# A change to a kernel

A Trainium2 kernel in raw Bass. Each change is traced through the code before it is run; then its result is given, and at the end why.

## The inputs

From the reference program:

~~~python
kernel_name = 'mk_decoder_postln_d1_seqx_r4_5ae26f'
~~~

The reference program's inputs, by name, type and shape:

~~~text
x: float32 [16, 112, 256]
ctx_768: float32 [16, 375, 192]
L0_attn_Wq: float32 [256, 256]
L0_attn_Wk: float32 [256, 64]
L0_attn_Wv: float32 [256, 64]
L0_attn_Wo: float32 [256, 256]
L0_xattn_Wq: float32 [256, 1024]
L0_xattn_Wk: float32 [192, 1024]
L0_xattn_Wv: float32 [192, 1024]
L0_xattn_Wout: float32 [1024, 256]
L0_xattn_bout: float32 [256]
L0_ffn_W1: float32 [1024, 256]
L0_ffn_b1: float32 [1024]
L0_ffn_W2: float32 [256, 1024]
L0_ffn_b2: float32 [256]
~~~

## The kernel

This version passes the check below. Parts that the changes do not touch are left out, as marked.

~~~python
from contextlib import ExitStack
import concourse.bass as bass
from concourse import mybir
F32 = mybir.dt.float32
F16 = mybir.dt.float16
ALU = mybir.AluOpType
ACT = mybir.ActivationFunctionType
AX = mybir.AxisListType
P = 128
NB, T, D = 16, 112, 256
NT = NB * T
NH_S, NG, DH_S = 16, 4, 16
# ... lines 13 to 15 left out
NKEY = NB * SC
NH, DH = 8, 128
INNER = NH * DH
# ... lines 19 to 21 left out
NKT = -(-NKEY // P)
LAST_KEYS = NKEY - (NKT - 1) * P
NKP = NKT * P
GT = 4
NGRP = -(-NKT // GT)
QB = 256
NQB = NT // QB
QT = QB // P
KC = GT * P
QC = 448
NQC = NT // QC
VW = 2 * DH + 1
OW = DH + 1
SIM_SCALE = 1.5 * DH ** -0.5
LIFT = 5.545177444479562 / SIM_SCALE
WA_Q, WA_K, WA_V = 0, NJ * P, NJ * P + P
WA_N = WA_V + NG * DH_S
CH = 1000
W12 = D * FF // P
WP = W12 // 4
# ... lines 42 to 50 stand in the diff
        SBUF = nc.sbuf_usable_end // 32 * 32 - base
        top.enter_context(nc.sbuf_tensor("slab", [P, SBUF // 4], F32))
        def at(off, name, shape, dt):
            return nc.alloc_sbuf_tensor_at(name, shape, dt, offset=base + off)
        def sem(name):
            return top.enter_context(nc.semaphore(name))
        def credit(eng, s, n):
# ... lines 58 to 73 stand in the diff
        ident = at(14336, "ident", [P, P], F32)
        ident16 = at(14848, "ident16", [P, P], F16)
        stats = at(15104, "stats", [T, NB, 6], F32)
        meanvar = at(15488, "meanvar", [T, NB, 2], F32)
        rstd = at(15616, "rstd", [T, NB], F32)
        b1s = at(15680, "b1s", [P, FF // P], F32)
        ctx_hi, ctx_lo, ctx_s = [at(CTX + i * NKP * 2, n, [P, NKP], F16)
                                 for i, n in enumerate(("ctx_hi", "ctx_lo", "ctx_s"))]
        w32 = at(CTX, "w32", [P, 2 * W12], F32)
# ... lines 83 to 95 stand in the diff
        res2 = at(KREG, "res2", [T, NB, D], F32)
        o_part = o_dram[:, 0:NH * OW]
# ... lines 98 to 103 stand in the diff
            n = [0]
            def run(ins):
                n[0] += 1
                ins.then_inc(s, 1)
                eng.wait_ge(s, n[0])
            return run
        class LayerNorm:
            def __init__(self, tag, first_bank, resid, norm_buf):
                self.bank, self.resid, self.norm_buf = first_bank, resid, norm_buf
                self.agg, self.sq, self.n, self.t, self.hi, self.lo, self.cp = [
                    sem(tag + n) for n in ("agg", "sqrt", "norm", "tr", "hi", "lo", "copy")]
# ... lines 115 to 125 left out
            def normalise(self, v, b, r):
                v.wait_ge(self.cp, b + 1)
                v.wait_ge(self.t, b + 1)
                v.tensor_scalar(self.norm_buf[r], self.resid[:, b, :], meanvar[:, b, 0:1],
                                rstd[:, bass.ds(b, 1)], ALU.subtract, ALU.mult).then_inc(self.n, 1)
# ... lines 131 to 133 left out
            def transpose(self, pe, b, r):
                pe.wait_ge(self.n, b + 1)
                pe.wait_ge(self.lo, b + 1)
# ... lines 137 to 140 left out
            def high(self, a, b, r):
                a.wait_ge(self.t, b + 3)
                a.activation(yT_hi[:, :, bass.ds(b * T, T)],
                             psum[:, self.bank + r, 0:2 * T].rearrange("p (k t) -> p k t", k=2),
                             ACT.Copy).then_inc(self.hi, 1)
            def low(self, v, b, r):
                v.wait_ge(self.hi, b + 1)
                v.tensor_tensor(yT_lo[:, :, bass.ds(b * T, T)],
                                psum[:, self.bank + r, 0:2 * T].rearrange("p (k t) -> p k t", k=2),
                                yT_hi[:, :, bass.ds(b * T, T)], ALU.subtract).then_inc(self.lo, 1)
# ... lines 151 to 171 left out
        s_x, s_wa, s_wo, s_res = sem("a_x"), sem("a_wa"), sem("a_wo"), sem("a_res")
        s_xh, s_xs = sem("a_xh"), sem("a_xs")
        s_stage = [sem(f"a_stage{r}") for r in range(2)]
        s_staged = sem("a_staged")
        s_const, s_g, s_prep, s_split = sem("a_const"), sem("a_g"), sem("a_prep"), sem("a_split")
        s_pj, s_ph, s_pl = sem("a_pj"), sem("a_ph"), sem("a_pl")
        (s_s, s_mx, s_sub, s_exp, s_T, s_ptc, s_av, s_rd, s_nrm, s_at, s_atc, s_wop, s_add, s_bn) = [
            sem("a_" + n) for n in ("s", "mx", "sub", "exp", "T", "ptc", "av", "rd", "nrm", "at",
                                    "atc", "wop", "add", "bn")]
        def halves(n, src):
            return [(lambda st: st[:, 0, 0:n], src[0:P]), (lambda st: st[0:64, 1, 0:n], src[P:CD]),
                    (lambda st: st[64:P, 1, 0:n], src[P:CD])]
        tasks = [[(lambda st: st[:, :, 0:INNER], Wq.rearrange("(k p) n -> p k n", p=P))],
                 halves(INNER, Wk), halves(INNER, Wv)]
        tasks += [halves(CH, ctxT[:, c * CH:(c + 1) * CH]) for c in range(NKEY // CH)]
        with nc.Block() as block:
            @block.sync
            def _(sp):
                sp.dma_start(x32[:, :, :], xT.rearrange("(k p) t -> p k t", p=P)).then_inc(s_x, 16)
                sp.dma_start(wa32[:, :, :], WA.rearrange("(k p) n -> p k n", p=P)).then_inc(s_wa, 16)
                sp.dma_start(wo32[:, :, :], Wo.rearrange("(k p) n -> p k n", p=P)).then_inc(s_wo, 16)
                sp.dma_start(res[:, :, :], x.rearrange("(b t) d -> t b d", t=T)).then_inc(s_res, 16)
                sp.dma_start(bout_b[:, :], bout.unsqueeze(0).broadcast_to([T, D])).then_inc(s_bias, 16)
                sp.dma_start(b1s[:, :], b1).then_inc(s_bias, 16)
                for i, task in enumerate(tasks):
                    if i >= 2:
# ... lines 198 to 203 stand in the diff
                run(g.memset(ident[:, :], 0.0))
                g.affine_select(out=ident[:, :], in_=ident[:, :], compare_op=ALU.not_equal, fill=1.0,
                                base=0, pattern=[[-1, P]], channel_multiplier=1).then_inc(s_const, 1)
                g.wait_ge(s_const, 1)
                run(g.tensor_copy(ident16[:, :], ident[:, :]))
# ... lines 209 to 216 stand in the diff
                    loaded[i % 2] += 16 * len(task)
                    g.wait_ge(s_stage[i % 2], loaded[i % 2])
# ... lines 219 to 233 stand in the diff
                        hi, lo, s = [t[:, c0:c0 + CH] for t in (ctx_hi, ctx_lo, ctx_s)]
                        run(g.tensor_copy(hi, st[:, 0, 0:CH]))
                        run(g.tensor_tensor(lo, st[:, 0, 0:CH], hi, ALU.subtract))
                        run(g.tensor_copy(s, st[:, 1, 0:CH]))
                        s_low = ctx_s[64:P, c0:c0 + CH]
                        run(g.tensor_tensor(s_low, st[64:P, 1, 0:CH], s_low, ALU.subtract))
                    if i == 3:
                        for t in (ctx_hi, ctx_lo, ctx_s):
                            run(g.tensor_copy(t[:, NKEY:NKP], t[:, 0:NKP - NKEY]))
                    g.sem_inc(s_staged, 1)
            @block.tensor
            def _(pe):
                pe.wait_ge(s_split, 2)
                with pe.Fori(0, NQC) as c:
                    cols = bass.ds(c * QC, QC)
# ... lines 249 to 268 left out
                def scores(b, r):
                    u = b * 2 + r
                    pe.wait_ge(s_sub, u + 1)
                    tok = bass.ds(b * T, T)
                    for jj in range(2):
                        j = 2 * r + jj
                        for n, (q, k) in enumerate(((q_hi, kb_hi), (q_hi, kb_lo), (q_lo, kb_hi))):
                            mm = pe.matmul(psum[0:T, j, 0:NG * T].rearrange("p (g t) -> p g t", g=NG),
                                           lhsT=q[:, j, tok], rhs=k[:, :, tok],
                                           start=(n == 0), stop=(n == 2))
                    mm.then_inc(s_s, 1)
# ... lines 280 to 335 left out
            def _(a):
                a.wait_ge(s_wa, 16)
                a.activation(wa_hi[:, :, :], wa32[:, :, :], ACT.Copy, scale=WSCALE).then_inc(s_split, 1)
                with a.Fori(0, NQC) as c:
                    cols = bass.ds(c * QC, QC)
# ... lines 341 to 383 left out
            def _(v):
                v.memset(kb_hi[:, :, :].bitcast(F32), 0.0).then_inc(s_prep, 1)
                def split_x(c):
                    cols = slice(c * QC, (c + 1) * QC)
                    v.tensor_copy(yT_hi[:, :, cols], x32[:, :, cols]).then_inc(s_xh, 1)
                    v.wait_ge(s_xh, c + 1)
                    v.tensor_tensor(yT_lo[:, :, cols], x32[:, :, cols], yT_hi[:, :, cols],
                                    ALU.subtract).then_inc(s_xs, 1)
# ... lines 392 to 394 left out
                v.scalar_tensor_tensor(wa_lo[:, :, :], wa32[:, :, :], WSCALE, wa_hi[:, :, :],
                                       ALU.mult, ALU.subtract).then_inc(s_split, 1)
# ... lines 397 to 400 left out
                with v.Fori(0, NQC) as c:
                    cols = bass.ds(c * QC, QC)
                    for j in range(NJ):
                        v.wait_ge(s_ph, c * 8 + j + 1)
                        v.scalar_tensor_tensor(q_lo[:, j, cols], psum[:, j, 0:QC], 1 / WSCALE,
                                               q_hi[:, j, cols], ALU.mult, ALU.subtract).then_inc(s_pl, 1)
                    for g in range(NG):
                        rows32 = slice(g * DPAD, (g + 1) * DPAD)
                        v.wait_ge(s_ph, c * 8 + NJ + g + 1)
                        v.scalar_tensor_tensor(kb_lo[rows32, g, cols], psum[rows32, NJ, 0:QC], 1 / WSCALE,
                                               kb_hi[rows32, g, cols], ALU.mult,
                                               ALU.subtract).then_inc(s_pl, 1)
# ... lines 413 to 416 left out
                def shift(b, r):
# ... lines 418 to 424 left out
                    for c in range(2):
                        ins = v.tensor_tensor(
# ... lines 427 to 429 left out
                    ins.then_inc(s_sub, 1)
                def normalise(b, r):
# ... lines 432 to 438 left out
                    for jj in range(2):
                        ins = v.tensor_tensor(
                            heads[:, 2 * r + jj, :, :], av[:, 4 * jj:4 * jj + 4, 0:DH_S],
                            rden[:, 4 * jj:4 * jj + 4].unsqueeze(2).broadcast_to([T, 4, DH_S]), ALU.mult)
                    ins.then_inc(s_nrm, 1)
# ... lines 444 to 465 left out
                batch(0, first=True)
                with v.Fori(1, NB - 1) as b:
                    batch(b)
                batch(NB - 1, last=True)
                normalise(NB - 1, 1)
# ... lines 471 to 477 stand in the diff
        e_hi = [at(EREG + i * 2048, f"e_hi{i}", [P, GT * QB], F16) for i in range(NEH)]
        e_lo = [at(EREG + (NEH + i) * 2048, f"e_lo{i}", [P, GT * QB], F16) for i in range(NEL)]
# ... lines 480 to 487 stand in the diff
                                     for i, n in enumerate(("scale", "above_of", "below_of"))]
        o_buf = at(SMALL + 160, "o_buf", [P, QT, OW], F32)
        (s_qk, s_kept, s_max, s_sub, s_hi, s_exp, s_cast, s_lo, s_av, s_fold2, s_fold, s_bc, s_ohi, s_oev, s_od,
         s_init) = [
            sem("b_" + n) for n in ("qk", "kept", "max", "sub", "hi", "exp", "cast", "lo", "av", "fold2", "fold",
                                    "bc", "ohi", "oev", "od", "init")]
        s_side, s_half, s_free = sem("b_side"), sem("b_half"), sem("b_free")
        s_w, s_abs, s_t, s_tern = sem("b_w"), sem("b_abs"), sem("b_t"), sem("b_ternary")
        s_wh, s_wl = sem("b_wout_hi"), sem("b_wout_lo")
        ln = LayerNorm("ln1_", 0, res, [t[0:T, :] for t in rows])
        st_full, st_hi, st_free = sem("st_full"), sem("st_hi"), sem("st_free")
        ST_BANKS = 6
        side16 = psum[:, 7, 0:QB // 2].bitcast(F16)
        def tiles_of(s):
            return NKT % GT if s == LAST_S else GT
        def cols_of(s):
# ... lines 504 to 509 stand in the diff
                return ("v", s - 8, 0) if s >= 8 else None
            if s == MAX_S + 1:
                return ("t", 0, h) if n + 1 < NBLK else None
            if s == 10:
# ... lines 514 to 532 stand in the diff
        def start(eng, task, norm_first, norm_second):
            for c in range(4):
                for half in range(2):
                    for r in range(2):
                        norm_first(c * 4 + 2 * half + r, r)
                    for x in range(2 - half):
                        task(c * 3 + 2 * half + x)
                    for r in range(2):
                        norm_second(c * 4 + 2 * half + r, r)
            for n in range(2):
                task(NGRP + n)
# ... lines 544 to 620 stand in the diff
                    pe.wait_ge(s_free, number)
                    for t in range(QT):
                        mm = pe.transpose(side16[:, t * P:(t + 1) * P], fold[:, t * P:(t + 1) * P], ident16[:, :])
                    mm.then_inc(s_side, 1)
                def spread(n, n_at, number):
                    pe.wait_ge(s_free, number + 1)
                    if n >= 0:
                        pe.wait_ge(s_sub, n_at * NGRP + NGRP)
# ... lines 629 to 631 left out
                                       start=True, stop=True)
                    mm.then_inc(s_bc, 1)
                def step(n, s, past=0):
                    n_at = n + past * NQB
                    number = side_number(n, s) + past * HEAD_SIDES
# ... lines 637 to 654 stand in the diff
                        transposes(n_at, number)
                def blocks(first, last, past=0):
                    for n in range(first, last):
                        for s in range(NGRP):
                            step(n, s, past)
# ... lines 660 to 666 stand in the diff
                with pe.Fori(0, NH // 2 - 2) as pairs:
                    blocks(2 * NQB, 4 * NQB, pairs * 2)
                blocks((NH - 2) * NQB, NBLK - 1)
                for s in range(NGRP):
                    step(NBLK - 1, s)
                    if s == 6:
                        pe.wait_ge(s_free, side_number(NBLK, 0))
# ... lines 674 to 677 left out
            def _(a):
                def keep_scores(f):
                    s = f % NGRP
                    a.wait_ge(s_qk, f + 1)
                    if f >= SLOTS:
                        a.wait_ge(s_lo, f - SLOTS + 1)
# ... lines 684 to 689 left out
                def exp_half(f):
                    n = cols_of(f % NGRP)
                    a.wait_ge(s_sub, f + 1)
                    if f >= NEH:
                        a.wait_ge(s_av, f - NEH + 1)
                    a.activation(e_hi[f % NEH][:, 0:n], ring[:, f % SLOTS, 0:n], ACT.Exp,
                                 scale=SIM_SCALE).then_inc(s_hi, 1)
                def exp_full(f):
                    slot = ring[:, f % SLOTS, 0:cols_of(f % NGRP)]
                    a.wait_ge(s_sub, f + 1)
                    if f % 2 == 0:
# ... lines 701 to 707 stand in the diff
                    elif what == "k":
                        cols = slice(index * KC, index * KC + tiles_of(index) * P)
# ... lines 710 to 716 stand in the diff
                    a.wait_ge(s_av, n * NGRP + NGRP)
                    if n > 0:
                        a.wait_ge(s_od, n * 16)
                    a.activation(o_buf[:, :, :], psum[:, 4:6, 0:OW], ACT.Copy).then_inc(s_ohi, 1)
                def start_task(number):
                    what, index = START[number]
                    a.wait_ge(st_full, number + 1)
                    bank = 2 + number % ST_BANKS
                    if what == "q":
                        dst, src = q_hi[:, index, :], psum[:, bank, 0:QB]
                    else:
                        n = tiles_of(index) * P
                        dst, src = k_hi[:, index * KC:index * KC + n], psum[:, bank, 0:n]
                    a.activation(dst, src, ACT.Copy, scale=1 / WSCALE).then_inc(st_hi, 1)
                ln.roots(a)
                start(a, start_task, lambda b, r: None, lambda b, r: ln.high(a, b, r))
                number = 0
                for f, n, s in steps():
# ... lines 735 to 743 left out
                    task = side_of(n, s)
# ... lines 745 to 750 left out
                    if n == NBLK - 1 and s < 4:
                        if s == 0:
                            a.wait_ge(s_wout, 16)
                        part = slice(2 * s, 2 * s + 2)
                        a.activation(wout_hi[:, part, :], wout32[:, part, :], ACT.Copy,
                                     scale=WSCALE).then_inc(s_wh, 1)
                store_output(NBLK - 1)
            @block.vector
            def _(v):
                def low_part(dst_hi, dst_lo, src):
                    return v.scalar_tensor_tensor(dst_lo, src, 1 / WSCALE, dst_hi, ALU.mult, ALU.subtract)
                def running_max(f):
                    s = f % NGRP
                    n = cols_of(s)
                    v.wait_ge(s_kept, f + 1)
                    if s == 0:
                        if f:
                            v.wait_ge(s_fold, f // NGRP)
                        ins = v.tensor_copy(run_max[:, :], pair(f))
                    else:
                        v.wait_ge(s_max, f)
                        ins = v.tensor_tensor(run_max[:, 0:n], pair(f)[:, 0:n], run_max[:, 0:n], ALU.max)
# ... lines 773 to 782 stand in the diff
                                    ALU.max).then_inc(s_free, 1)
                def subtract(f):
                    n, s = f // NGRP, f % NGRP
                    t = tiles_of(s)
                    slot = ring[:, f % SLOTS, 0:t * QB].rearrange("p (i q) -> p i q", i=t)
                    v.wait_ge(s_bc, n + 1)
                    v.scalar_tensor_tensor(slot, slot, LIFT, psum[:, 6, 0:QB].unsqueeze(1).broadcast_to([P, t, QB]),
                                           ALU.add, ALU.subtract).then_inc(s_sub, 1)
                def add_low(n):
                    v.wait_ge(s_ohi, n + 1)
# ... lines 793 to 799 stand in the diff
                    elif what == "k":
                        cols = slice(index * KC, index * KC + tiles_of(index) * P)
# ... lines 802 to 809 stand in the diff
                    what, index = START[number]
                    v.wait_ge(st_hi, number + 1)
                    bank = 2 + number % ST_BANKS
                    if what == "q":
                        ins = low_part(q_hi[:, index, :], q_lo[:, index, :], psum[:, bank, 0:QB])
                    else:
                        n = tiles_of(index) * P
                        cols = slice(index * KC, index * KC + n)
                        ins = low_part(k_hi[:, cols], k_lo[:, cols], psum[:, bank, 0:n])
                    ins.then_inc(st_free, 1)
# ... lines 820 to 832 left out
                def ternary(piece):
                    cols, of = slice(piece * WP, (piece + 1) * WP), slice(piece // 4, piece // 4 + 1)
                    if piece:
                        v.wait_ge(s_tern, 2 * piece)
                    v.tensor_scalar(below[:, :], w32[:, cols], below_of[:, of], None,
                                    ALU.is_lt).then_inc(s_tern, 1)
                    v.wait_ge(s_tern, 2 * piece + 1)
                    v.scalar_tensor_tensor(w12t[:, cols], w32[:, cols], above_of[:, of], below[:, :],
                                           ALU.is_gt, ALU.subtract).then_inc(s_tern, 1)
                def low_wout(part):
                    v.wait_ge(s_wh, part + 1)
                    of = slice(2 * part, 2 * part + 2)
                    v.scalar_tensor_tensor(wout_lo[:, of, :], wout32[:, of, :], WSCALE, wout_hi[:, of, :],
# ... lines 846 to 854 stand in the diff
                    if s != MAX_S + 2 and 0 <= ready < NF_ALL:
                        subtract(ready)
                    if s == 0 and n > 0:
                        add_low(n - 1)
                    if f + LEAD < NF_ALL:
                        running_max(f + LEAD)
                    if s == MAX_S + 2 and 0 <= ready < NF_ALL:
                        subtract(ready)
                    task = side_of(n, s)
                    if task is not None:
                        if task[0] == "t":
                            rows_max(number)
# ... lines 867 to 869 left out
                        number += 1
                    if s == MAX_S and n + 1 < NBLK:
# ... lines 872 to 874 left out
                    if n == NBLK - 2 and s >= 8:
                        weight_sum(s - 8)
                    if n == NBLK - 1:
# ... lines 878 to 880 left out
                        elif s == 6:
                            v.wait_ge(s_side, number + 1)
# ... lines 883 to 886 left out
                add_low(NBLK - 1)
            @block.gpsimd
            def _(g):
                credit(g, ln.cp, 2)
                g.wait_ge(s_bias, 32)
# ... lines 892 to 897 stand in the diff
                    slot = ring[:, f % SLOTS, 0:n]
                    g.wait_ge(s_exp, f + 1)
                    if f >= NEL:
                        g.wait_ge(s_av, f - NEL + 1)
                    if f % 2:
                        casts += 1
                        g.tensor_copy(e_hi[f % NEH][:, 0:n], slot).then_inc(s_cast, 1)
                        g.wait_ge(s_cast, casts)
                    g.tensor_tensor(e_lo[f % NEL][:, 0:n], slot, e_hi[f % NEH][:, 0:n],
                                    ALU.subtract).then_inc(s_lo, 1)
            @block.sync
            def _(sp):
                sp.wait_ge(ln.cp, NB + 2)
                sp.dma_start(res_dram.rearrange("(b t) d -> t b d", t=T), res[:, :, :]).then_inc(s_keep, 16)
                def store(h, qb):
                    sp.wait_ge(s_oev, h * NQB + qb + 1)
                    sp.dma_start(o_part[qb * QB:(qb + 1) * QB, h * OW:(h + 1) * OW].rearrange(
                        "(t p) w -> p t w", p=P), o_buf[:, :, :]).then_inc(s_od, 16)
# ... lines 916 to 921 stand in the diff
                                     W1T.rearrange("(k p) n -> p k n", p=P)).then_inc(s_w, 16)
                        sp.dma_start(w32[:, W12:2 * W12].rearrange("p (k n) -> p k n", k=FF // P),
                                     W2T.rearrange("(k p) n -> p k n", p=P)).then_inc(s_w, 16)
                        sp.dma_start(b2_b[:, :], b2.unsqueeze(0).broadcast_to([T, D])).then_inc(s_b2, 16)
                        sp.dma_start(wout32[:, :, :], Wout.rearrange("(h d) n -> d h n", d=DH)).then_inc(s_wout, 16)
                    if (h, qb) == (NH - 1, NQB - 3):
                        sp.wait_ge(s_free, side_number(NBLK - 2, 0))
                        for r in range(2):
                            sp.wait_ge(s_od, (NBLK - NQB + 1) * 16)
                            sp.dma_start(raw[r][:, :, :].rearrange("p h w -> p (h w)"),
                                         o_part[r * T:(r + 1) * T, :]).then_inc(s_raw[r], 16)
                        sp.wait_ge(s_qk, NF_ALL)
                        sp.dma_start(res2[:, :, :], res_dram.rearrange("(b t) d -> t b d", t=T)).then_inc(s_back, 16)
        w1t = w12t[:, 0:W12].rearrange("p (k n) -> p k n", k=2)
        w2t = w12t[:, W12:2 * W12].rearrange("p (k n) -> p k n", k=FF // P)
        o_sum = [at(RING + r * 4096, f"o_sum{r}", [T, NH, DH], F32) for r in range(2)]
# ... lines 938 to 940 left out
        (s_rd, s_on, s_tr, s_hi, s_lo, s_wp, s_add, s_bn) = [
            sem("c_" + n) for n in ("rd", "on", "tr", "hi", "lo", "wp", "add", "bn")]
        with nc.Block() as block:
            @block.sync
            def _(sp):
                sp.wait_ge(s_od, NBLK * 16)
                with counted(sp, 2, NB, 2) as b:
                    for r in range(2):
                        sp.wait_ge(s_on, b + r - 1)
                        sp.dma_start(raw[r][:, :, :].rearrange("p h w -> p (h w)"),
                                     o_part[bass.ds((b + r) * T, T), :]).then_inc(s_raw[r], 16)
            @block.vector
            def _(v):
                def normalise(b, r):
                    v.wait_ge(s_raw[r], b * 8 + 16)
                    v.reciprocal(rden[r][:, :], raw[r][:, :, DH]).then_inc(s_rd, 1)
# ... lines 957 to 961 left out
                def low(b, r):
                    v.wait_ge(s_hi, b + (r + 1))
                    v.tensor_tensor(oT_lo[r][:, :, :].rearrange("p (c h) t -> p c (h t)", c=2),
                                    psum[:, 2 * r:2 * r + 2, 0:4 * T],
                                    oT_hi[r][:, :, :].rearrange("p (c h) t -> p c (h t)", c=2),
                                    ALU.subtract).then_inc(s_lo, 1)
# ... lines 968 to 994 left out
            def _(a):
                with counted(a, 0, NB, 2) as b:
                    for r in range(2):
                        a.wait_ge(s_tr, b + (r + 3))
                        a.wait_ge(s_wp, b + (r + 1))
                        a.activation(oT_hi[r][:, :, :].rearrange("p (c h) t -> p c (h t)", c=2),
                                     psum[:, 2 * r:2 * r + 2, 0:4 * T], ACT.Copy).then_inc(s_hi, 1)
            @block.tensor
            def _(pe):
                def transposes(b, r):
                    pe.wait_ge(s_on, b + (r + 1))
                    pe.wait_ge(s_lo, b + (r + 1))
# ... lines 1007 to 1010 left out
                def project(b, r):
                    pe.wait_ge(s_lo, b + (r + 3))
# ... lines 1013 to 1028 left out
        NF, NI = FF // P, QC // T
# ... lines 1030 to 1036 left out
        (s_f1, s_ge, s_hh, s_hl, s_f2, s_add, s_bn, s_agg, s_sq, s_n3, s_out) = [
            sem("d_" + n) for n in ("f1", "ge", "hh", "hl", "f2", "add", "bn", "agg", "sq", "n3", "out")]
        ln2 = LayerNorm("ln2_", 6, res2, norm_buf2)
        with nc.Block() as block:
            @block.tensor
            def _(pe):
# ... lines 1043 to 1051 left out
                def chunk(c, last=False):
                    pe.wait_ge(ln2.lo, c * NI + NI + 2)
# ... lines 1054 to 1073 left out
            def _(a):
                def chunk(c, last=False):
                    for f in range(NF):
                        a.wait_ge(s_f1, c * NF + f + 1)
                        a.wait_ge(s_hl, c * NF + f + 1)
                        ins = a.activation(h32[f % 2][:, :], psum[:, f % 4, 0:QC], ACT.Gelu,
# ... lines 1080 to 1082 left out
                        if f % 2 == 0:
                            ins = a.activation(hT_hi[:, f, :], psum[:, f % 4, 0:QC], ACT.Gelu,
                                               bias=b1s[:, f:f + 1])
                        ins.then_inc(s_ge, 1)
# ... lines 1087 to 1100 left out
            def _(v):
# ... lines 1102 to 1110 left out
                def third_norm(c):
# ... lines 1112 to 1121 left out
                    for i in range(NI):
                        batch = res2[:, c * NI + i, :]
                        v.tensor_scalar(batch, batch, meanvar3[:, i, 0:1], rstd3[:, i:i + 1],
                                        ALU.subtract, ALU.mult).then_inc(s_n3, 1)
# ... lines 1126 to 1128 left out
                def chunk(c, last=False):
                    ahead = c * NI + NI
# ... lines 1131 to 1133 left out
                    for f in range(NF):
# ... lines 1135 to 1138 left out
                        v.tensor_tensor(hT_lo[:, f, :], h32[f % 2][:, :], hT_hi[:, f, :],
                                        ALU.subtract).then_inc(s_hl, 1)
# ... lines 1141 to 1161 left out
            def _(g):
# ... lines 1163 to 1168 left out
            def _(sp):
                with counted(sp, 0, NB, 2) as b:
                    sp.wait_ge(s_n3, b + 2)
                    sp.dma_start(out[bass.ds(b * T, 2 * T), :].rearrange("(i t) d -> t i d", t=T),
                                 res2[:, bass.ds(b, 2), :]).then_inc(s_out, 16)
                sp.wait_ge(s_out, NB * 8)
# ... lines 1175 to 1202 left out
~~~

## The check

Each version is built for the chip and then run in the instruction-level simulator with its race detector on. The run must end, and the outputs must be finite and agree with the reference within bounds. A version can fail by a data race, a semaphore race, a deadlock, NaN or inf, wrong values, a read of memory that it has not written, or a refusal by the build. The simulator fills memory that was never written with NaN and refuses most reads of bytes that still belong to an earlier tile.

## Change 1, to the kernel above

~~~diff
--- before.py
+++ after.py
@@ -42,9 +42,12 @@
 NBLK = NH * NQB
 NF_ALL = NBLK * NGRP
 LEAD, SLOTS = 17, 16
-SUB_AHEAD, EXP_AHEAD, NEH, NEL = 4, 3, 4, 3
+SUB_AHEAD, EXP_AHEAD, NEH, NEL = 4, 3, 4, 4
 LAST_S = NGRP - 1
 MAX_S = (NGRP - 1) - (LEAD - NGRP)
+MAIN_G = 9
+MAIN_T = MAIN_G * GT
+NW = 12
 def build(nc, xT, x, WA, Wo, ctxT, Wq, Wk, Wv, Wout, bout, W1T, b1, W2T, b2, o_dram, out):
     with ExitStack() as top:
         base = -(-nc.sbuf_base // 32) * 32
@@ -58,16 +61,17 @@
             eng.sem_inc(s, n)
         psum = top.enter_context(nc.psum_tensor("psum", [P, 8, 512], F32))
         CTX = 15712
-        WQ = CTX + 3 * NKP * 2
-        WKV = WQ + 8192
-        KREG = WKV + 16384
+        WREG = CTX + 3 * NKP * 2
+        VREG2 = WREG + 2 * NW * 256
+        KREG = VREG2 + 18528
         VREG = KREG + 2 * NKP * 2
-        QREG = VREG + 24160
+        VTAIL = VREG + 18528
+        QREG = VTAIL + 5664
         RING = QREG + 2048
         EREG = RING + SLOTS * 4096
         RUN = EREG + (NEH + NEL) * 2048
         FOLD = RUN + 2048
-        SMALL = FOLD + 1536
+        SMALL = FOLD + 512
         assert SMALL + 1216 <= SBUF
         yT_hi = at(0, "yT_hi", [P, 2, NT], F16)
         yT_lo = at(7168, "yT_lo", [P, 2, NT], F16)
@@ -83,13 +87,12 @@
         w12t = at(CTX + 16384, "w12t", [P, 2 * W12], F16)
         b2_b = at(CTX + 24576, "b2_b", [T, D], F32)
         wout32 = at(CTX + 25600, "wout32", [P, NH, D], F32)
-        wq_hi = at(WQ, "wq_hi", [P, 2, INNER], F16)
-        wq_lo = at(WQ + 4096, "wq_lo", [P, 2, INNER], F16)
-        wkv = {n: [at(WKV + (4 * i + j) * 2048, f"w{n}_{part}", [P, INNER], F16)
-                   for j, part in enumerate(("hi", "lo", "s_hi", "s_lo"))] for i, n in enumerate("kv")}
-        raw = [at(WQ, "raw0", [T, NH, OW], F32), at(WKV + 8192, "raw1", [T, NH, OW], F32)]
-        wout_hi = at(WKV, "wout_hi", [P, NH, D], F16)
-        wout_lo = at(WKV + 4096, "wout_lo", [P, NH, D], F16)
+        wall = at(WREG, "wall", [P, NH, NW, DH], F16)
+        wpack = [wall[:, i, :, :] for i in range(2)]
+        raw = [at(VREG + r * 4128, f"raw{r}", [T, NH, OW], F32) for r in range(2)]
+        wout_hi = at(VREG + 8256, "wout_hi", [P, NH, D], F16)
+        wout_lo = at(VREG + 12352, "wout_lo", [P, NH, D], F16)
+        w_dram = nc.dram_tensor("w_scratch", (NH, P, NW * DH), F16, kind="Internal").ap()
         res = at(RING + 12 * 4096, "res", [T, NB, D], F32)
         rows = [at(RING + 11 * 4096 + r * 1024, f"rows{r}", [P, D], F32) for r in range(2)]
         bout_b = at(RING + 11 * 4096 + 2048, "bout_b", [T, D], F32)
@@ -98,6 +101,7 @@
         res_dram = o_dram[:, NH * OW:NH * OW + D]
         s_raw, s_b2, s_bias = [sem(f"raw{r}") for r in range(2)], sem("b2"), sem("bias")
         s_keep, s_back, s_wout = sem("res_out"), sem("res_back"), sem("wout")
+        s_wsave, s_pack = sem("w_saved"), sem("w_pack")
         def counted(eng, start, end, step):
             return eng.Fori(start, end - step + 1, step)
         def chain(eng, s):
@@ -198,6 +202,8 @@
                         sp.wait_ge(s_staged, i - 1)
                     for dst, src in task:
                         sp.dma_start(dst(stage[i % 2]), src).then_inc(s_stage[i % 2], 16)
+                sp.dma_start(w_dram[2:NH].rearrange("h p n -> p h n"),
+                             wall[:, 2:NH, :, :].rearrange("p h c d -> p h (c d)")).then_inc(s_wsave, 16)
             @block.gpsimd
             def _(g):
                 run = chain(g, s_g)
@@ -209,8 +215,8 @@
                 g.memset(kb_lo[:, :, :].bitcast(F32), 0.0).then_inc(s_prep, 1)
                 g.memset(vs[:, :, :, :], 1.0).then_inc(s_prep, 1)
                 g.wait_ge(s_prep, 3)
-                for n in "kv":
-                    run(g.memset(wkv[n][3][64:P, :], 0.0))
+                for c in (7, 11):
+                    run(g.memset(wall[64:P, :, c, :], 0.0))
                 loaded = [0, 0]
                 for i, task in enumerate(tasks):
                     st = stage[i % 2]
@@ -219,15 +225,17 @@
                     if i < 3:
                         flat = st[:, :, 0:INNER]
                         run(g.tensor_scalar(flat, flat, WSCALE, 1.0, ALU.mult, ALU.mult))
+                        top_rows, rest = [st[:, k, 0:INNER].rearrange("p (h d) -> p h d", h=NH) for k in range(2)]
                     if i == 0:
-                        run(g.tensor_copy(wq_hi[:, :, :], flat))
-                        run(g.tensor_tensor(wq_lo[:, :, :], flat, wq_hi[:, :, :], ALU.subtract))
+                        for k, src in enumerate((top_rows, rest)):
+                            run(g.tensor_copy(wall[:, :, k, :], src))
+                            run(g.tensor_tensor(wall[:, :, 2 + k, :], src, wall[:, :, k, :], ALU.subtract))
                     elif i in (1, 2):
-                        hi, lo, s_hi, s_lo = wkv["kv"[i - 1]]
-                        run(g.tensor_copy(hi[:, :], st[:, 0, 0:INNER]))
-                        run(g.tensor_tensor(lo[:, :], st[:, 0, 0:INNER], hi[:, :], ALU.subtract))
-                        run(g.tensor_copy(s_hi[:, :], st[:, 1, 0:INNER]))
-                        run(g.tensor_tensor(s_lo[0:64, :], st[0:64, 1, 0:INNER], s_hi[0:64, :],
+                        c = 4 * i
+                        run(g.tensor_copy(wall[:, :, c, :], top_rows))
+                        run(g.tensor_tensor(wall[:, :, c + 1, :], top_rows, wall[:, :, c, :], ALU.subtract))
+                        run(g.tensor_copy(wall[:, :, c + 2, :], rest))
+                        run(g.tensor_tensor(wall[0:64, :, c + 3, :], rest[0:64], wall[0:64, :, c + 2, :],
                                             ALU.subtract))
                     else:
                         c0 = (i - 3) * CH
@@ -471,7 +479,8 @@
                 residual(NB - 1)
         k_hi = at(KREG, "k_hi", [P, NKP], F16)
         k_lo = at(KREG + NKP * 2, "k_lo", [P, NKP], F16)
-        v_all = at(VREG, "v_all", [P, NKT, VW], F16)
+        v_main = [at(o, f"v_main{i}", [P, MAIN_T, VW], F16) for i, o in enumerate((VREG, VREG2))]
+        v_tail = at(VTAIL, "v_tail", [P, NKT - MAIN_T, VW], F16)
         q_hi = at(QREG, "qx_hi", [P, 2, QB], F16)
         q_lo = at(QREG + 1024, "qx_lo", [P, 2, QB], F16)
         ring = at(RING, "ring", [P, SLOTS, GT * QB], F32)
@@ -480,8 +489,7 @@
         ones = at(CTX + 33792, "ones", [P, P], F32)
         run_max = at(RUN, "run_max", [P, GT * QB], F16)
         below = at(RUN, "below", [P, WP], F32)
-        fold2 = at(FOLD, "fold2", [P, 2 * QB], F16)
-        fold = at(FOLD + 1024, "fold", [P, QB], F16)
+        fold = at(FOLD, "fold", [P, QB], F16)
         row_max = at(SMALL, "row_max", [P, QT], F16)
         sum_p = at(SMALL + 32, "sum_p", [P, 8], F32)
         scale, above_of, below_of = [at(SMALL + 64 + 32 * i, n, [P, 2], F32)
@@ -504,6 +512,9 @@
             return tiles_of(s) * QB
         def pair(f):
             return psum[:, 2 * (f % 2):2 * (f % 2) + 2, :].rearrange("p c x -> p (c x)")
+        V_TAIL = {2: 9, 4: 10, 6: 11}
+        V_NEXT = {2: 0, 4: 1, 6: 2}
+        K_NEXT = [{8: 0, 9: 1, 11: 2}, {0: 3, 2: 4, 4: 5, 6: 6, 8: 7, 9: 8}, {0: 9, 2: 10, 4: 11}]
         def side_of(n, s):
             h, qb = n // NQB, n % NQB
             if n == -2:
@@ -514,19 +525,23 @@
                 return ("q", n + 3, (n + 3) // NQB) if n + 3 < NBLK else None
             if n == -1:
                 return ("v", s + 4, 0) if s < 5 else None
-            if qb == 0 and s < 3:
-                return "v", s + 9, h
-            if h < NH - 1 and qb == NQB - 3 and s >= 8:
-                return "k", {8: 0, 9: 1, 11: 2}[s], h + 1
-            if h < NH - 1 and qb == NQB - 2 and s < 10:
-                return "k", s + 3 if s < 7 else s + 2, h + 1
-            if h < NH - 1 and qb == NQB - 1 and s > 0:
-                return "v", {8: 6, 9: 7, 11: 8}[s] if s > 7 else s - 1, h + 1
-            return None
+            if qb == 0:
+                return ("v", V_TAIL[s], h) if s in V_TAIL else None
+            if h == NH - 1:
+                return None
+            if qb < 4:
+                return ("v", V_NEXT[s] + 3 * (qb - 1), h + 1) if s in V_NEXT else None
+            return ("k", K_NEXT[qb - 4][s], h + 1) if s in K_NEXT[qb - 4] else None
+        ORDER = [(n, s) for n in range(-2, NBLK) for s in range(NGRP) if (n, s) >= (-2, NGRP - LEAD % NGRP)]
+        SIDES = [(n, s, side_of(n, s)) for n, s in ORDER if side_of(n, s) is not None]
+        DONE = {task: i + 1 for i, (n, s, task) in enumerate(SIDES)}
         def side_number(n, s):
-            before = [(m, t) for m in range(-2, n + 1) for t in range(NGRP) if (m, t) < (n, s)]
-            return sum(side_of(m, t) is not None for m, t in before if (m, t) >= (-2, NGRP - LEAD % NGRP))
+            return sum((m, t) < (n, s) for m, t, task in SIDES)
         HEAD_SIDES = side_number(NQB, 0) - side_number(0, 0)
+        def v_of(h, g):
+            if g < MAIN_G:
+                return v_main[h % 2][:, g * GT:(g + 1) * GT, :]
+            return v_tail[:, (g - MAIN_G) * GT:(g - MAIN_G) * GT + tiles_of(g), :]
         def steps():
             return [(f, f // NGRP, f % NGRP) for f in range(-LEAD, NF_ALL)]
         START = [("k", c) for c in range(NGRP)] + [("q", 0), ("q", 1)]
@@ -544,77 +559,86 @@
         with nc.Block() as block:
             @block.tensor
             def _(pe):
-                def scores(f, more, s, qpar):
+                def scores(f, more, more_sides, s, qpar):
                     if f >= 2:
                         pe.wait_ge(s_max, more + (f - 1))
+                    n, head = f // NGRP, f // NGRP // NQB
+                    made = [DONE["q", n, head]] if s == 0 and n >= 2 else []
+                    made += [DONE["k", s, head]] if n % NQB == 0 and n > 0 else []
+                    if made:
+                        pe.wait_ge(s_free, more_sides + max(made))
                     for i in range(tiles_of(s)):
                         keys = slice((s * GT + i) * P, (s * GT + i + 1) * P)
                         for n, (k, q) in enumerate(((k_hi, q_hi), (k_hi, q_lo), (k_lo, q_hi))):
                             mm = pe.matmul(psum[:, 2 * (f % 2) + i // 2, (i % 2) * QB:(i % 2 + 1) * QB],
                                            lhsT=k[:, keys], rhs=q[:, qpar, :], start=(n == 0), stop=(n == 2))
                     mm.then_inc(s_qk, 1)
-                def attend(f, more):
+                def attend(f, more, more_sides):
                     s = f % NGRP
                     pe.wait_ge(s_lo, more + (f + 1))
                     e_hi_f, e_lo_f = e_hi[s % NEH], e_lo[s % NEL]
+                    n, h = f // NGRP, f // NGRP // NQB
+                    if n % NQB == 0:
+                        pe.wait_ge(s_free, more_sides + DONE["v", s, h])
+                    v_f = v_of(h, s)
                     for i in range(tiles_of(s)):
                         tile = s * GT + i
                         last_tile = tile == NKT - 1
                         keys = slice(0, LAST_KEYS if last_tile else P)
                         for t in range(QT):
                             cols = slice(i * QB + t * P, i * QB + (t + 1) * P)
-                            pe.matmul(psum[:, 4 + t, 0:VW], lhsT=e_hi_f[keys, cols], rhs=v_all[keys, tile, :],
+                            pe.matmul(psum[:, 4 + t, 0:VW], lhsT=e_hi_f[keys, cols], rhs=v_f[keys, i, :],
                                       start=(s == 0 and i == 0), stop=False)
                             mm = pe.matmul(psum[:, 4 + t, 0:OW], lhsT=e_lo_f[keys, cols],
-                                           rhs=v_all[keys, tile, 0:OW], start=False, stop=last_tile)
+                                           rhs=v_f[keys, i, 0:OW], start=False, stop=last_tile)
                     mm.then_inc(s_av, 1)
-                def key_product(bank, hd, c):
-                    whi, wlo, wshi, wslo = wkv["k"]
+                def key_product(bank, h, c):
+                    whi, wlo, wshi, wslo = [wpack[h % 2][:, 4 + j, :] for j in range(4)]
                     n = cols_of_keys(c)
                     for x, (w, y) in enumerate(((whi, ctx_hi), (whi, ctx_lo), (wlo, ctx_hi),
                                                 (wshi, ctx_s), (wslo, ctx_s))):
-                        mm = pe.matmul(psum[:, bank, 0:n], lhsT=w[:, hd], rhs=y[:, c * KC:c * KC + n],
+                        mm = pe.matmul(psum[:, bank, 0:n], lhsT=w, rhs=y[:, c * KC:c * KC + n],
                                        start=(x == 0), stop=(x == 4))
                     return mm
-                def value_product(bank, hd, g):
-                    whi, wlo, wshi, wslo = wkv["v"]
+                def value_product(bank, h, g):
+                    whi, wlo, wshi, wslo = [wpack[h % 2][:, 8 + j, :] for j in range(4)]
                     for i in range(tiles_of(g)):
                         keys = slice((g * GT + i) * P, (g * GT + i + 1) * P)
                         for x, (y, w) in enumerate(((ctx_hi, whi), (ctx_hi, wlo), (ctx_lo, whi),
                                                     (ctx_s, wshi), (ctx_s, wslo))):
-                            mm = pe.matmul(psum[:, bank, i * DH:(i + 1) * DH], lhsT=y[:, keys], rhs=w[:, hd],
+                            mm = pe.matmul(psum[:, bank, i * DH:(i + 1) * DH], lhsT=y[:, keys], rhs=w,
                                            start=(x == 0), stop=(x == 4))
                     return mm
-                def query_product(bank, hd, q0):
+                def query_product(bank, h, q0):
                     for x, (k, w, y) in enumerate([(k, w, y) for k in range(2) for w, y in (
-                            (wq_hi, yT_hi), (wq_hi, yT_lo), (wq_lo, yT_hi))]):
-                        mm = pe.matmul(psum[:, bank, 0:QB], lhsT=w[:, k, hd], rhs=y[:, k, q0:q0 + QB],
-                                       start=(x == 0), stop=(x == 5))
+                            (0, yT_hi), (0, yT_lo), (2, yT_hi))]):
+                        mm = pe.matmul(psum[:, bank, 0:QB], lhsT=wpack[h % 2][:, w + k, :],
+                                       rhs=y[:, k, q0:q0 + QB], start=(x == 0), stop=(x == 5))
                     return mm
                 def cols_of_keys(c):
                     return tiles_of(c) * P
-                def columns(h):
-                    return bass.ds(h * DH, DH)
                 def start_task(number):
                     what, index = START[number]
                     if number >= ST_BANKS:
                         pe.wait_ge(st_free, number - ST_BANKS + 1)
                     bank = 2 + number % ST_BANKS
                     if what == "k":
-                        key_product(bank, columns(0), index).then_inc(st_full, 1)
+                        key_product(bank, 0, index).then_inc(st_full, 1)
                     else:
                         if index == 0:
                             pe.wait_ge(ln.lo, NB + 2)
-                        query_product(bank, columns(0), index * QB).then_inc(st_full, 1)
+                        query_product(bank, 0, index * QB).then_inc(st_full, 1)
                 def side(n, s, past, number):
                     what, index, h = side_of(n, s)
                     pe.wait_ge(s_free, number)
                     if what == "k":
-                        mm = key_product(7, columns(h + past), index)
+                        mm = key_product(7, h, index)
                     elif what == "v":
-                        mm = value_product(7, columns(h + past), index)
+                        if index == 0 and h >= 2:
+                            pe.wait_ge(s_pack, past * 16 + (h - 1) * 16)
+                        mm = value_product(7, h, index)
                     else:
-                        mm = query_product(7, columns(h + past), index % NQB * QB)
+                        mm = query_product(7, h, index % NQB * QB)
                     mm.then_inc(s_side, 1)
                 def transposes(n_at, number):
                     pe.wait_ge(s_fold, n_at + 2)
@@ -637,18 +661,16 @@
                     ahead = s + LEAD
                     target, ts = n + ahead // NGRP, ahead % NGRP
                     if target < NBLK:
-                        if s == MAX_S + 1 and n >= 0:
-                            pe.wait_ge(s_free, number)
-                        scores(n * NGRP + ahead, past * NQB * NGRP, ts, target % 2)
+                        scores(n * NGRP + ahead, past * NQB * NGRP, past * HEAD_SIDES, ts, target % 2)
                     task = side_of(n, s)
                     if task is not None and task[0] != "t":
                         side(n, s, past, number)
                     if n >= 0 and s == 1:
                         if n >= 1:
                             pe.wait_ge(s_oev, n_at)
-                        attend(n * NGRP, past * NQB * NGRP)
+                        attend(n * NGRP, past * NQB * NGRP, past * HEAD_SIDES)
                     if n >= 0 and s > 0:
-                        attend(n * NGRP + s, past * NQB * NGRP)
+                        attend(n * NGRP + s, past * NQB * NGRP, past * HEAD_SIDES)
                     if s == MAX_S + 2 and -1 <= n < NBLK - 1:
                         spread(n, n_at, number - 1)
                     if task is not None and task[0] == "t":
@@ -660,7 +682,7 @@
                 credit(pe, ln.t, 2)
                 start(pe, start_task, lambda b, r: None, lambda b, r: ln.transpose(pe, b, r))
                 pe.wait_ge(st_free, len(START))
-                pe.wait_ge(s_init, 1)
+                pe.wait_ge(s_init, 3)
                 for f, n, s in steps()[0:LEAD]:
                     step(n, s)
                 blocks(0, 2 * NQB)
@@ -701,7 +723,7 @@
                         a.wait_ge(s_hi, f // 2 + 1)
                     a.activation(slot, slot, ACT.Exp, scale=SIM_SCALE).then_inc(s_exp, 1)
                 def high_half(n, s, number):
-                    what, index, _ = side_of(n, s)
+                    what, index, h = side_of(n, s)
                     a.wait_ge(s_side, number + 1)
                     if what == "q":
                         dst, src = q_hi[:, index % 2, :], psum[:, 7, 0:QB]
@@ -710,7 +732,9 @@
                         dst, src = k_hi[:, cols], psum[:, 7, 0:tiles_of(index) * P]
                     else:
                         t = tiles_of(index)
-                        dst = v_all[:, index * GT:index * GT + t, 0:DH]
+                        if index == 0 and h == 1:
+                            a.wait_ge(s_init, 3)
+                        dst = v_of(h, index)[:, :, 0:DH]
                         src = psum[:, 7, 0:t * DH].rearrange("p (g d) -> p g d", g=t)
                     a.activation(dst, src, ACT.Copy, scale=1 / WSCALE).then_inc(s_half, 1)
                 def store_output(n):
@@ -773,10 +797,11 @@
                     ins.then_inc(s_max, 1)
                 def fold_max(n):
                     v.wait_ge(s_max, n * NGRP + NGRP)
-                    v.tensor_tensor(fold2[:, :], run_max[:, 0:2 * QB], run_max[:, 2 * QB:4 * QB],
+                    v.tensor_tensor(run_max[:, 0:2 * QB], run_max[:, 0:2 * QB], run_max[:, 2 * QB:4 * QB],
                                     ALU.max).then_inc(s_fold2, 1)
                     v.wait_ge(s_fold2, n + 1)
-                    v.tensor_tensor(fold[:, :], fold2[:, 0:QB], fold2[:, QB:2 * QB], ALU.max).then_inc(s_fold, 1)
+                    v.tensor_tensor(fold[:, :], run_max[:, 0:QB], run_max[:, QB:2 * QB],
+                                    ALU.max).then_inc(s_fold, 1)
                 def rows_max(number):
                     v.wait_ge(s_side, number + 1)
                     v.tensor_reduce(row_max[:, :], side16.rearrange("p (t k) -> p t k", t=QT), AX.X,
@@ -793,7 +818,7 @@
                     v.tensor_tensor(o_buf[:, :, 0:DH], psum[:, 4:6, OW:VW], o_buf[:, :, 0:DH],
                                     ALU.add).then_inc(s_oev, 1)
                 def low_half(n, s, halves):
-                    what, index, _ = side_of(n, s)
+                    what, index, h = side_of(n, s)
                     v.wait_ge(s_half, halves)
                     if what == "q":
                         ins = low_part(q_hi[:, index % 2, :], q_lo[:, index % 2, :], psum[:, 7, 0:QB])
@@ -802,8 +827,8 @@
                         ins = low_part(k_hi[:, cols], k_lo[:, cols], psum[:, 7, 0:tiles_of(index) * P])
                     else:
                         t = tiles_of(index)
-                        group = slice(index * GT, index * GT + t)
-                        ins = low_part(v_all[:, group, 0:DH], v_all[:, group, OW:VW],
+                        group = v_of(h, index)
+                        ins = low_part(group[:, :, 0:DH], group[:, :, OW:VW],
                                        psum[:, 7, 0:t * DH].rearrange("p (g d) -> p g d", g=t))
                     ins.then_inc(s_free, 1)
                 def start_task(number):
@@ -846,9 +871,10 @@
                                            ALU.mult, ALU.subtract).then_inc(s_wl, 1)
                 credit(v, ln.lo, 2)
                 ln.statistics(v)
-                v.memset(v_all[:, :, DH:OW], 1.0).then_inc(s_init, 1)
+                v.memset(v_main[0][:, :, DH:OW], 1.0).then_inc(s_init, 1)
+                v.memset(v_tail[:, :, DH:OW], 1.0).then_inc(s_init, 1)
                 start(v, start_task, lambda b, r: ln.normalise(v, b, r), lambda b, r: ln.low(v, b, r))
-                v.wait_ge(s_init, 1)
+                v.wait_ge(s_init, 2)
                 number, halves = 0, 0
                 for f, n, s in steps():
                     ready = f + SUB_AHEAD
@@ -892,6 +918,8 @@
                 with counted(g, 0, NB, 2) as b:
                     for r in range(2):
                         ln.keep(g, b + r, r, bout_b[:, :])
+                g.wait_ge(s_wsave, 16)
+                g.memset(v_main[1][:, :, DH:OW], 1.0).then_inc(s_init, 1)
                 casts = 0
                 for f in range(NF_ALL):
                     n = cols_of(f % NGRP)
@@ -916,6 +944,11 @@
                 for n in range(NBLK):
                     h, qb = n // NQB, n % NQB
                     store(h, qb)
+                    if qb == 3 and h + 2 < NH:
+                        sp.wait_ge(s_free, DONE["q", (h + 1) * NQB - 1, h])
+                        sp.wait_ge(s_wsave, 16)
+                        sp.dma_start(wpack[h % 2][:, :, :].rearrange("p c d -> p (c d)"),
+                                     w_dram[h + 2]).then_inc(s_pack, 16)
                     if (h, qb) == (NH - 1, 1):
                         sp.wait_ge(s_free, side_number(n, 0))
                         sp.dma_start(w32[:, 0:W12].rearrange("p (k n) -> p k n", k=2),
~~~

### Trace

1. Inventory, in diff order.
- Constants: NEL 3→4; MAIN_G, MAIN_T, NW added.
- Layout: WREG, VREG2, VTAIL; KREG through SMALL shift; the fold area shrinks.
- `wall`, `wpack`, `w_dram` replace `wq_*` and `wkv`; `raw`, `wout_hi`, `wout_lo` move to VREG.
- New semaphores `s_wsave`, `s_pack`.
- Phase A: a DMA saves heads 2..7; GpSimd packs weights into `wall`.
- `v_all` becomes `v_main[0/1]` and `v_tail`; `fold2` goes away.
- New side schedule, `DONE`, `v_of`.
- PE: per-group `s_free` waits in `scores` and `attend`, `s_pack` wait, `s_init` 3.
- ACT, DVE, GpSimd: destinations through `v_of`, in-place fold, three `s_init` increments.
- SP: reload of `wpack`.

2. Sizes. The old V area 24160 at 514 B per tile gives NKT = 47, so NKP = 6016, NGRP = 12, NQB = 7, NBLK = 56, MAX_S = 6. `v_main` is 36·514 = 18504, within 18528; `v_tail` is 11·514 = 5654, within 5664. WREG = 15712+36096 = 51808; VREG2 = 57952; KREG = 76480; VREG = 100544; VTAIL = 119072; QREG = 124736; RING = 126784; EREG = 192320; RUN = 208704; FOLD = 210752; SMALL = 211264. The assert needs 212480. The Trainium skill's SBUF page leaves 208 KiB = 212992 after the scratch, so it holds for a base up to 512 B. The base is not printed. `o_buf` ends at SMALL+160+1032 = SMALL+1192, inside.

3. `wall` is 8·12·128·2 = 24576 B, ending at 76384, below KREG. Heads 0 and 1 fill 6144 B, exactly up to VREG2. Heads 2..7 share bytes with `v_main[1]`. Is the save complete before they are overwritten? The save is issued after the loop, whose last trip i=8 waits `s_staged` ≥ 7; tasks 0..2 are complete then, and rows 64.. of slots 7 and 11 were zeroed before them. GpSimd does `g.wait_ge(s_wsave, 16)` before its `memset`, and ACT waits `s_init` ≥ 3 before V group 0 of head 1. DVE low parts follow `s_half`. Ordered.

4. Packing. q: slots 0,1 are high, 2,3 low; `wpack[..][:, w + k, :]` with w 0 or 2 matches. k: slots 4..7; v: 8..11; `4 + j` and `8 + j` match. Shapes are [128,8,128] on both sides, and [64,8,128] for the low part of `rest` in k and v. Save and reload are [128,6,1536] and [128,1536].

5. Sides per head: t 7, q 7, V tail 3, V next 9, K next 12 = 38. Positions s=7 (t) and s=10 (q) collide with none of 0,2,4,6,8,9,11. Head 6 still has all q (n ≤ 48 < 53), so the PE loop's `past * HEAD_SIDES` adds 0 then 76, right for heads 2,3 and 4,5. Parity of `h % 2` survives since past is even.

6. K overwrite. Last scores of head h: ts=0 at (qb4,s7), ts=11 at (qb5,s6). K0 is rewritten at (qb4,s8), K1 at s9, K2 at s11, K3 at (qb5,s0), K6 at s6, K11 at (qb6,s4); each follows its last reader in PE order, and writers wait `s_side`. The next head reads K0 at (qb5,s7), K4 at s11, K8 at (qb6,s3), K9 at s4 (made s0), K11 at s6 (made s4). Each wait names an already issued side, so no cycle.

7. The removed `s_free` wait at s=7: is q still protected? `scores` at target s=0, n≥2 waits `DONE["q", n, head]`; q n is made at block n-3, s=10, and read from block n-2, s=7. Its slot was last read for block n-2 up to step (n-3, s=6), before the product. q 0 and 1 come from START, closed by `st_free`.

8. V buffers. Head h+1 main groups are written at qb 1..3, s 2,4,6. The other buffer's last reader is head h-1, whose attends precede these products in PE order; ACT writes after `s_side`. Tail groups 9,10,11 are written at qb0, s 2,4,6; the former head's attends ended in the previous block, and the first readers are s 9..11, after `DONE["v", s, h]`. Head 0 gets groups 0..3 at n=-2 and 4..8 at n=-1, so every key exists. Ones columns of all three buffers are memset, and later writes touch only 0:DH and OW:VW.

9. `wpack` reload at qb=3 of head h waits the last q of head h (block 7h+3, s=10). K and V of head h were produced earlier, so the slot is free. First use for head h+2 is V0 at head h+1, qb1, s2: `past*16 + (h-1)*16` gives 16 for head 2 and 32+32 = 64 for head 5. Can two reloads fill the same count? The next reload waits a q side of head h+1, which lies behind the PE's wait for the previous reload. One is in flight at a time.

10. `s_init`: two DVE increments and one GpSimd increment, while DVE waits 2. Could memset one plus GpSimd's increment meet it? GpSimd's increment comes after all `ln.keep` calls, which consume `rows` made by `normalise`, queued on DVE behind both memsets. The body of `keep` is left out, but its source is that output. The Trainium skill states DVE is strict FIFO, so both DVE increments precede. PE and ACT wait the full 3. GpSimd's route there needs LN and the save only, not a PE step, so no deadlock.

11. In-place fold: the first op reads and writes `run_max[0:512]` with identical patterns; DVE waits `s_fold2` before the second. The next `running_max` at s==0 waits `s_fold` ≥ its block number, covering the second read. `below` on the same bytes comes after `rows_max`, behind PE's `s_fold` wait. NEL=4: 12 is a multiple of 4, so PE's `s % NEL` equals GpSimd's `f % NEL`, and the credit is `f - NEL + 1`.

12. Tail. `raw` (2·4128), `wout_hi`, `wout_lo` end at VREG+16448, inside `v_main[0]`, last read by head 6. `raw` waits `s_od` ≥ 50·16, past block 48; `wout_hi` is written in block 55. ctx is overwritten by `w32` after `side_number(50,0)`, which includes head 7's tail V at block 49. Placement of the phase C operands `oT_*` is left out.

13. Weighing: no fault is established. The riskiest new access is `v_main[1]` over the saved `wall` heads, closed by `g.wait_ge(s_wsave, 16)` and ACT's `s_init` wait. Remaining doubt lies with the partial `s_init` wait of 2, the tight slab, and unseen placements. A pass is forecast.

Verdict before the run: it passes the check (chance of passing: 77 in 100).

### Result

The version passed the check. It also gave the right result on a Trainium2 chip.

## Why change 1 passed

A near version read memory that it had not written, or went out of bounds:

~~~text
RuntimeError: Attempt to read data for sbuf tensor wpack0_65 (id: 23) accessed memory that's potentially conflicting with
  - wall_64 (line 57, 
~~~

From that version to this one:

~~~diff
--- before.py
+++ after.py
@@ -89,5 +89,5 @@
         wout32 = at(CTX + 25600, "wout32", [P, NH, D], F32)
         wall = at(WREG, "wall", [P, NH, NW, DH], F16)
-        wpack = [at(WREG + i * NW * 256, f"wpack{i}", [P, NW, DH], F16) for i in range(2)]
+        wpack = [wall[:, i, :, :] for i in range(2)]
         raw = [at(VREG + r * 4128, f"raw{r}", [T, NH, OW], F32) for r in range(2)]
         wout_hi = at(VREG + 8256, "wout_hi", [P, NH, D], F16)
@@ -564,8 +564,8 @@
                         pe.wait_ge(s_max, more + (f - 1))
                     n, head = f // NGRP, f // NGRP // NQB
-                    if s == 0 and n >= 2:
-                        pe.wait_ge(s_free, more_sides + DONE["q", n, head])
-                    if n % NQB == 0 and n > 0:
-                        pe.wait_ge(s_free, more_sides + DONE["k", s, head])
+                    made = [DONE["q", n, head]] if s == 0 and n >= 2 else []
+                    made += [DONE["k", s, head]] if n % NQB == 0 and n > 0 else []
+                    if made:
+                        pe.wait_ge(s_free, more_sides + max(made))
                     for i in range(tiles_of(s)):
                         keys = slice((s * GT + i) * P, (s * GT + i + 1) * P)
~~~

The easiest place to break was the identity of the weight bytes. GpSimd packs every head through `wall[:, :, c, :]`, while PE reads heads 0 and 1 through `wpack[h % 2]`.

Here `wpack = [wall[:, i, :, :] for i in range(2)]` makes those reads views of the tensor that was written. The near version allocated separate tensors at the same bytes with `at(WREG + i * NW * 256, f"wpack{i}", ...)`. Its message says a read of `wpack0_65` conflicts with `wall_64`. The names are certain; the reading instruction is not printed and is likely the first key product of head 0. The governing rule stands in the check: the simulator refuses most reads of bytes that still belong to an earlier tile. The message applies it to two tensors allocated over the same bytes. The addresses agree, so the arithmetic was sound and only the name was wrong.

The near version also waited separately on q and k sides where this one waits for `max(made)`. The message does not concern that difference.

The real reuse of bytes, heads 2 to 7 of `wall` under `v_main[1]`, is ordered. `g.wait_ge(s_wsave, 16)` precedes the ones memset, and ACT waits for `s_init` 3 before group 0 of head 1. PE waits for 16 on `s_pack`, the count of the first reload, before it first uses head 2's weights. `v_main[1]` is written under its own name before it is read.

The trace in hindsight. The forecast was right. Steps 3, 8 and 9 carried it: save before overwrite, buffer turnover, reload counts. Step 4 matched weight slots but never asked under which tensor name `wpack` reads bytes packed through `wall`, the point on which the near version failed.

Step 10 is false where it says GpSimd's route needs "LN and the save only, not a PE step". `normalise` has `v.wait_ge(self.t, b + 1)`, and PE's `credit(pe, ln.t, 2)` covers only b = 0 and 1; later batches need PE transposes. No deadlock follows, because those stand before `pe.wait_ge(s_init, 3)`.

Step 10 also rested on the left-out body of `keep`, and step 11's order for `below` on left-out lines. The pass settles the slab size, the `s_init` wait of 2 and the unseen placements for this check.

To carry over. When a change packs data through one tensor and reads it through another name at the same offset, check that the reader is a view of the written tensor or is itself written first; equal addresses do not satisfy this simulator.
